# A change to a kernel

A Trainium2 kernel in raw Bass. Each change is traced through the code before it is run; then its result is given, and at the end why.

## The inputs

From the reference program:

~~~python
kernel_name = 'mk_adaln_d1_jaxref_r8_ed65a6'
_drawn_inputs = setup_inputs
def setup_inputs(seed: int=0):
    np.random.seed(seed)
    _w = jnp.asarray
    def _L0_attn_setup():
        import jax, jax.numpy as jnp
        import numpy as np
        H = 512
        D = H // 4
        key = jax.random.key(seed)
        k1, k2, k3, k4, k5 = jax.random.split(key, 5)
        x = jax.random.normal(k1, (4, 512, H), dtype=jnp.float32)
        s_in = 1.0 / np.sqrt(H)
        Wqkv = jax.random.normal(k2, (H, 3 * D), dtype=jnp.float32) * s_in
        bqkv = jax.random.normal(k3, (3 * D,), dtype=jnp.float32) * 0.01
        Wo = jax.random.normal(k4, (D, H), dtype=jnp.float32) * (1.0 / np.sqrt(D))
        bo = jax.random.normal(k5, (H,), dtype=jnp.float32) * 0.01
        return {'x': x, 'Wqkv': Wqkv, 'bqkv': bqkv, 'Wo': Wo, 'bo': bo}
    _L0_attn_in = _L0_attn_setup()
    def _L0_ffn_setup():
        import jax, jax.numpy as jnp
        import numpy as np
        NUM_EXPERTS = 4
        HIDDEN = 512
        RANK = 8
        ALPHA = 8.0
        SCALE = ALPHA / RANK
        key = jax.random.key(seed)
        ks = jax.random.split(key, 6)
        B, T, H, E, R = (4, 512, HIDDEN, NUM_EXPERTS, RANK)
        x = jax.random.normal(ks[0], (B, T, H), dtype=jnp.float32)
        W_up = jax.random.normal(ks[1], (H, H), dtype=jnp.float32) / np.sqrt(H)
        gate_w = jax.random.normal(ks[2], (E, H), dtype=jnp.float32) / np.sqrt(H)
        expert_bias = jnp.zeros((E,), dtype=jnp.float32)
        lora_A = jax.random.normal(ks[3], (E, R, H), dtype=jnp.float32) / np.sqrt(H)
        lora_B = jax.random.normal(ks[4], (E, H, R), dtype=jnp.float32) * 0.01
        return {'x': x, 'W_up': W_up, 'gate_w': gate_w, 'expert_bias': expert_bias, 'lora_A': lora_A, 'lora_B': lora_B}
    _L0_ffn_in = _L0_ffn_setup()
    _L0_c = _w((lambda *s: np.random.randn(*s).astype(np.float32) * 0.05)(4, 512))
    _L0_wmod = _w((lambda *s: np.random.randn(*s).astype(np.float32) * 0.05)(512, 6 * 512) * 512 ** (-0.5))
    _d = {'L0_attn_x': _L0_attn_in['x'], 'L0_attn_Wqkv': _L0_attn_in['Wqkv'], 'L0_attn_bqkv': _L0_attn_in['bqkv'], 'L0_attn_Wo': _L0_attn_in['Wo'], 'L0_attn_bo': _L0_attn_in['bo'], 'L0_ffn_W_up': _L0_ffn_in['W_up'], 'L0_ffn_gate_w': _L0_ffn_in['gate_w'], 'L0_ffn_expert_bias': _L0_ffn_in['expert_bias'], 'L0_ffn_lora_A': _L0_ffn_in['lora_A'], 'L0_ffn_lora_B': _L0_ffn_in['lora_B'], 'L0_c': _L0_c, 'L0_wmod': _L0_wmod}
    _x0 = _d['L0_attn_x']
    _d['L0_attn_x'] = jax.random.normal(jax.random.fold_in(jax.random.key(seed), 1), (4, 512, 512), dtype=_x0.dtype)
    del _x0
    return _d
def setup_inputs(seed=0):
    import zlib
    import numpy as np
    out = dict(_drawn_inputs(seed))
    spreads = {'L0_ffn_expert_bias': (0.0, 0.8)}
    factors = {'L0_attn_Wqkv': 2.671,
     'L0_attn_bqkv': 8.0,
     'L0_attn_Wo': 2.689,
     'L0_attn_bo': 8.0,
     'L0_ffn_gate_w': 8.0,
     'L0_ffn_lora_A': 8.0,
     'L0_ffn_lora_B': 8.0}
    for name, (base, spread) in spreads.items():
        noise = np.random.default_rng([zlib.crc32(name.encode()), seed]).standard_normal(out[name].shape)
        drawn = base * np.exp(spread * noise) if base else spread * noise
        out[name] = jnp.asarray(drawn.astype(out[name].dtype))
    for name, factor in factors.items():
        out[name] = (out[name] * factor).astype(out[name].dtype)
    return out
~~~

## The kernel

This version passes the check below. Parts that the changes do not touch are left out, as marked.

~~~python
from contextlib import ExitStack
import concourse.bass as bass
from concourse import mybir
ALU = mybir.AluOpType
ACT = mybir.ActivationFunctionType
AX_X = mybir.AxisListType.X
F32 = mybir.dt.float32
F32R = mybir.dt.float32r
P = 128
B = 4
T = 512
H = 512
D = 128
E = 4
R = 8
NT = T // P
NK = H // P
ER = E * R
# ... lines 19 to 47 stand in the diff
        if b == 1:
            order += [(f[1], "gate_row", "gb")]
# ... lines 50 to 69 left out
def adaln_block(nc: bass.Bass, x, wqkv, bqkv, wo, bo, wup, gate_w, expert_bias, lora_a, lora_b, c, wmod, out):
    place, earlier = psum_plan()
    with ExitStack() as ctx:
        def sb(name, shape, dt=F32):
            return ctx.enter_context(nc.sbuf_tensor(name, shape, dt))
        def sem(name):
# ... lines 76 to 95 stand in the diff
        gb_bc = sb("gb_bc", [P, 2, H])
        bo_bc = sb("bo_bc", [P, H])
        gabo = sb("gabo", [P, H])
        bqkv_col = sb("bqkv_col", [P, 3])
        qb_row = sb("qb_row", [2 * B, 3 * D])
# ... lines 101 to 104 left out
        stage = sb("stage", [P, NK, H])
        wqkv_hi = sb("wqkv_hi", [P, NK, 3 * D], F32R)
        wqkv_lo = sb("wqkv_lo", [P, NK, 3 * D], F32R)
# ... lines 108 to 116 left out
        xn1 = sb("xn1", [P, NT, H])
        xn2_p = sb("xn2_p", [P, NT, H])
# ... lines 119 to 128 left out
        v_lo = sb("v_lo", [P, NT, D], F32R)
# ... lines 130 to 142 stand in the diff
        rstd = sb("rstd", [P, 2, NT])
        shift = sb("shift", [P, 2, NT])
        row_max = sb("row_max", [P, NT])
        neg_max = sb("neg_max", [P, NT])
# ... lines 147 to 153 stand in the diff
        first_mod_in = {s: [sem(f"first_mod_in_{s}{kt}") for kt in range(NK)] for s in ("sa", "ca")}
# ... lines 155 to 159 left out
        gates_out = sem("gates_out")
# ... lines 161 to 168 stand in the diff
            gateA_psum gzw_hi_ready gzw_lo_ready loraB_rep_ready loraB_psum lb_hi_ready lb_ready
            fb_psum fb_hi_ready fb_rows_ready gzb_psum gzb_sum_ready gz_bias_ready
            ln1_stats ln1_aggr ln1_var ln1_rstd ln1_shift xn1_ready xn1_late_ready x1T_psum h1_hi h1_lo
# ... lines 172 to 176 left out
        S = {n: sem(n) for n in names}
        def at(*name):
# ... lines 179 to 186 stand in the diff
            return {
                "cT": ("silu_step", 4), "gateA": ("gzw_lo_ready", 1), "loraB": ("lb_ready", 1),
                "wupT": ("wup_lo_ready", b + 1), "qb_row": ("qb_row_ready", 1), "qb_col": ("qb_sum_ready", 1),
# ... lines 190 to 192 left out
                "V": ("v_lo_ready", b + 1), "S": ("p_ready", NT * b + i + 1), "PT": ("pt_lo", NT * b + i + 1),
                "O": ("o_lo_ready", b + 1), "Y": ("x2_ready", NT * b + i + 1),
# ... lines 195 to 201 stand in the diff
                engine.wait_ge(S["xn1_ready"], NT * b + t)
# ... lines 203 to 209 left out
        def _(sp):
# ... lines 211 to 241 left out
            sp.dma_start(raw["sb"][:], wmod_v[SECTION["sb"]]).then_inc(mod_in["sb"], 16)
            sp.dma_start(ga_rows[0:E, :], gate_w).then_inc(ga_rows_in, 16)
            sp.dma_start(ga_rows[E:GZ, :], lora_a.rearrange("e r h -> (e r) h")).then_inc(ga_rows_in, 16)
            for e in range(E):
                sp.dma_start(lora_b_raw[:, :, e * R:(e + 1) * R],
# ... lines 247 to 258 stand in the diff
            wait_used("cb")
            sp.dma_start(xs[:, 2], x_v[2]).then_inc(x_in[2], 16)
            wait_used("gb")
            sp.dma_start(xs[:, 3], x_v[3]).then_inc(x_in[3], 16)
# ... lines 263 to 278 left out
        def _(pe):
            def keep_warm(dst, n):
                for _ in range(n):
                    nc.tensor.matmul(dst[:, 0:P], ident[:], ident[:], start=True, stop=True)
            def open_bank(*name):
                before = earlier[name]
                if before is not None:
                    ready, count = emptied(*before)
                    pe.wait_ge(S[ready], count)
                return at(*name)
            def products(dst, pairs, first=True, last=True):
                total = 3 * len(pairs)
# ... lines 291 to 296 left out
            def modulation(s, kts=range(NK)):
                dst = open_bank("mod", s) if kts[0] == 0 else at("mod", s)
                for kt in kts:
                    if s in first_mod_in:
                        pe.wait_ge(first_mod_in[s][kt], 16)
                    elif kt == 0:
# ... lines 303 to 316 stand in the diff
                pe.wait_ge(S["gate_col_ready"], i + 1)
                for kt in range(NK):
                    mm = nc.tensor.transpose(dst[0:B, kt * P:(kt + 1) * P], gate_col[:, i, kt, :], ident[:])
                mm.then_inc(S["gate_row_psum"], 1)
            def qkv_shift_rows():
                dst = open_bank("qb_row")
                pe.wait_ge(S["sa_split_ready"], 2)
                for kt in range(NK):
                    both = sa_split[:, kt].rearrange("p a b -> p (a b)")
                    nc.tensor.matmul(dst[0:2 * B, 0:3 * D], both, wqkv_lo[:, kt, :], start=kt == 0, stop=False)
                    mm = nc.tensor.matmul(dst[0:2 * B, 0:3 * D], both, wqkv_hi[:, kt, :], start=False, stop=kt == NK - 1)
# ... lines 328 to 335 left out
            def first_x1_transposes(tiles):
                for t in tiles:
                    xn1_done(pe, 0, t + 1)
                    for kt in range(NK):
                        dst = open_bank("x1T", 0, kt) if t == 0 else at("x1T", 0, kt)
                        mm = nc.tensor.transpose(dst[:, t * P:(t + 1) * P], xn1[:, t, kt * P:(kt + 1) * P], ident[:])
                        if t == NT - 1:
                            mm.then_inc(S["x1T_psum"], 1)
            def x1_transposes(b):
                xn1_done(pe, b)
                for kt in range(NK):
                    dst = open_bank("x1T", b, kt)
# ... lines 348 to 361 stand in the diff
                                      first=kt == 0, last=kt == NK - 1)
# ... lines 363 to 398 left out
            def out_projection(b):
# ... lines 400 to 423 left out
            def gate_and_lora_a(b):
# ... lines 425 to 430 left out
                for kt in range(NK):
# ... lines 432 to 437 left out
                    mm = nc.tensor.matmul(dst[0:2 * GZ, :], w, h2lo[:, kt, :], start=False, stop=kt == NK - 1)
# ... lines 439 to 450 stand in the diff
                pe.wait_ge(S["zsel_ready"], 2 * b + 1)
# ... lines 452 to 473 left out
            def gate_transposes():
                dst = open_bank("gateA")
                pe.wait_ge(ga_rows_in, 32)
                for kt in range(NK):
                    mm = nc.tensor.transpose(dst[:, kt * GZ:(kt + 1) * GZ], ga_rows[:, kt * P:(kt + 1) * P],
                                             ident[0:GZ, 0:GZ])
                mm.then_inc(S["gateA_psum"], 1)
            def lora_b_transposes():
                dst = open_bank("loraB")
                pe.wait_ge(S["loraB_rep_ready"], 3)
                for kt in range(NK):
                    mm = nc.tensor.transpose(dst[0:ZROWS, kt * P:(kt + 1) * P],
                                             lora_b_rep[:, kt].rearrange("p a z -> p (a z)"), ident[:])
                mm.then_inc(S["loraB_psum"], 1)
            def w_up_transposes(kts):
# ... lines 489 to 522 left out
            modulation("ca", (1,))
# ... lines 524 to 559 stand in the diff
            for b in range(1, B):
# ... lines 561 to 613 left out
        def _(act):
            def h1_high(b, kts=range(NK)):
                for kt in kts:
                    act.wait_ge(S["x1T_psum"], NK * b + kt + 1)
                    if b == 0 and kt == 0:
                        act.wait_ge(S["modT_ready"], 1)
                    if b and kt == 0:
# ... lines 621 to 630 stand in the diff
                    if b:
# ... lines 632 to 656 left out
            def pt_high(b, tiles=range(NT)):
# ... lines 658 to 664 left out
            def o_high(b):
                act.wait_ge(S["O_psum"], b + 1)
                if b:
                    act.wait_ge(S["Y_psum"], NT * b)
                nc.scalar.activation(o_hi[:], at("O", b)[:], ACT.Copy).then_inc(S["o_hi_ready"], 1)
            def ln1_normalise(b):
                for t in range(NT):
# ... lines 672 to 679 stand in the diff
                act.wait_ge(wqkv_in[kt], 16)
                nc.scalar.activation(wqkv_hi[:, kt, :], raw["wqkv"][:, kt, 0:3 * D], ACT.Copy).then_inc(S["wqkv_hi_ready"], 1)
            def ln2_normalise(b, tiles=range(NT)):
                for t in tiles:
                    act.wait_ge(S["ln2_shift"], NT * b + t + 1)
                    if t == 0:
                        act.wait_ge(S["PT_psum"], NT * (b + 1))
                    nc.scalar.activation(xn2_p[:, t, :], xs[:, b, t, :], ACT.Identity, bias=shift[:, 1, t:t + 1],
                                         scale=rstd[:, 1, t:t + 1]).then_inc(S["xn2_ready"], 1)
# ... lines 689 to 705 left out
            def wo_high(b):
                act.wait_ge(S["wo_ga_ready"], b + 1)
                if b:
                    act.wait_ge(S["Y_psum"], NT * b)
                nc.scalar.activation(wo_hi[:], wo_ga[:], ACT.Copy).then_inc(S["wo_hi_ready"], 1)
# ... lines 711 to 723 left out
            def wup_high(kts):
                for kt in kts:
                    act.wait_ge(S["wupT_psum"], kt + 1)
                    nc.scalar.activation(wup_hi[:, kt, :], at("wupT", kt)[:], ACT.Copy).then_inc(S["wup_hi_ready"], 1)
            act.wait_ge(S["cT_psum"], 1)
# ... lines 729 to 772 stand in the diff
                o_high(b)
# ... lines 774 to 788 left out
        def _(dve):
            def ln1_stats(b, tiles):
                for t in tiles:
                    if b == 0:
                        dve.wait_ge(x0_in[t], 16)
                    elif t == 0:
                        dve.wait_ge(x_in[b], 16)
                        xn1_done(dve, b - 1)
                    nc.vector.bn_stats(stats[:, 0, t, :], xs[:, b, t, :]).then_inc(S["ln1_stats"], 1)
            def ln1_moments(b):
# ... lines 799 to 811 left out
            def first_ln1_normalise(tiles):
                for t in tiles:
                    dve.wait_ge(S["ln1_rstd"], t + 1)
                    nc.vector.tensor_scalar(xn1[:, t, :], xs[:, 0, t, :], moments[:, 0, t, 0:1], rstd[:, 0, t:t + 1],
                                            ALU.subtract, ALU.mult).then_inc(S["xn1_ready"], 1)
            def second_ln1_normalise():
                dve.wait_ge(S["ln1_rstd"], NT + 1)
                dve.wait_ge(S["x1T_psum"], NK)
# ... lines 820 to 828 stand in the diff
                dve.wait_ge(S["modT_ready"], 1 + ("ca", "cb").index(s))
            def split_sa():
                total = section("sa").rearrange("p (k b) -> p k b", k=NK)
                nc.vector.tensor_copy(sa_split[:, :, 0, :], total).then_inc(S["sa_split_ready"], 1)
                dve.wait_ge(S["sa_split_ready"], 1)
                nc.vector.tensor_tensor(sa_split[:, :, 1, :], total, sa_split[:, :, 0, :].bitcast(F32),
                                        ALU.subtract).then_inc(S["sa_split_ready"], 1)
            def split_sb():
                total = section("sb").rearrange("p (k b) -> p k b", k=NK).unsqueeze(2).to_broadcast([P, NK, 2, B])
                both = sb_wide[:, :, ZROWS:ZROWS + 4 * B].rearrange("p k (d a b) -> p k d a b", d=2, a=2)
                dve.wait_ge(S["pool_const"], 1)
                nc.vector.tensor_copy(both[:, :, :, 0, :], total).then_inc(S["sb_split_ready"], 1)
                dve.wait_ge(S["sb_split_ready"], 1)
                nc.vector.tensor_tensor(both[:, :, :, 1, :], total, both[:, :, :, 0, :].bitcast(F32),
                                        ALU.subtract).then_inc(S["sb_split_ready"], 1)
            def gate_columns(s):
                i = ("ga", "gb").index(s)
# ... lines 846 to 864 stand in the diff
                                        AX_X, ALU.add).then_inc(S["qb_sum_ready"], 1)
                dve.wait_ge(S["qb_sum_ready"], 1)
                dve.wait_ge(bqkv_in, 16)
                nc.vector.tensor_tensor(qb[:], qb_sum[:], bqkv_col[:].unsqueeze(2).to_broadcast([P, 3, B]),
                                        ALU.add).then_inc(S["qb_ready"], 1)
# ... lines 870 to 872 left out
                nc.vector.tensor_reduce(gz_sum[:], at("gzb")[0:2 * GZ, 0:2 * B].rearrange("p (a b) -> p b a", a=2),
                                        AX_X, ALU.add).then_inc(S["gzb_sum_ready"], 1)
# ... lines 875 to 882 left out
            def h1_low(b, kts=range(NK)):
                for kt in kts:
                    dve.wait_ge(S["h1_hi"], NK * b + kt + 1)
                    nc.vector.scalar_tensor_tensor(h1lo[:, kt, :], at("x1T", b, kt)[:], modT["ca"][:, kt, b:b + 1],
                                                   h1hi[:, kt, :].bitcast(F32), ALU.mult,
                                                   ALU.subtract).then_inc(S["h1_lo"], 1)
            def h2_low(b):
                for kt in range(NK):
                    dve.wait_ge(S["h2_hi"], NK * b + kt + 1)
                    nc.vector.scalar_tensor_tensor(h2lo[:, kt, :], at("x2T", b, kt)[:], modT["cb"][:, kt, b:b + 1],
                                                   h2hi[:, kt, :].bitcast(F32), ALU.mult,
                                                   ALU.subtract).then_inc(S["h2_lo"], 1)
# ... lines 895 to 898 left out
                    nc.vector.scalar_tensor_tensor(h2lo[:, kt, q], at("x2T", LAST, t)[:, kt * P:(kt + 1) * P],
                                                   modT["cb"][:, kt, LAST:B], h2hi[:, kt, q].bitcast(F32), ALU.mult,
                                                   ALU.subtract).then_inc(S["h2_lo"], 1)
            def qk_low(b):
                for j in range(2):
                    dve.wait_ge(S["qk_hi_ready"], 2 * b + j + 1)
                    nc.vector.scalar_tensor_tensor(qk_lo[:, j, :], at("qkv", b, j)[:], qb[:, j, b:b + 1],
                                                   qk_hi[:, j, :].bitcast(F32), ALU.add,
                                                   ALU.subtract).then_inc(S["qk_lo_ready"], 1)
            def v_low(b):
                dve.wait_ge(S["v_hi_ready"], b + 1)
                nc.vector.tensor_tensor(v_lo[:].rearrange("p t d -> p (t d)"), at("V", b)[:],
                                        v_hi[:].bitcast(F32).rearrange("p t d -> p (t d)"),
                                        ALU.subtract).then_inc(S["v_lo_ready"], 1)
            def maxima(b):
# ... lines 914 to 919 left out
            def pt_low(b, tiles=range(NT)):
                for t in tiles:
                    dve.wait_ge(S["pt_hi"], NT * b + t + 1)
                    q = slice(t * P, (t + 1) * P)
                    nc.vector.tensor_tensor(plo[:, :, q], at("PT", b, t)[:].rearrange("p (k q) -> p k q", k=NT),
                                            phi[:, :, q].bitcast(F32), ALU.subtract).then_inc(S["pt_lo"], 1)
            def inverse_sums(b):
                dve.wait_ge(S["p_ready"], NT * (b + 1))
                nc.vector.reciprocal(row_inv[:], row_sum[:]).then_inc(S["inv_ready"], 1)
            def o_low(b):
                dve.wait_ge(S["o_hi_ready"], b + 1)
                nc.vector.tensor_tensor(o_lo[:], at("O", b)[:], o_hi[:].bitcast(F32),
                                        ALU.subtract).then_inc(S["o_lo_ready"], 1)
            def residual(b, t):
# ... lines 934 to 937 left out
                nc.vector.scalar_tensor_tensor(xs[:, b, t, :], at("Y", b, t)[:], row_inv[:, t:t + 1],
                                               xs[:, b, t, :], ALU.mult, ALU.add).then_inc(S["x2_ready"], 1)
            def ln2_moments(b, t):
# ... lines 941 to 947 left out
                nc.vector.tensor_scalar(var_eps[:, 1, t:t + 1], moments[:, 1, t, 1:2], LN_EPS, None,
# ... lines 949 to 973 stand in the diff
                    dve.wait_ge(S["zT_psum"], b)
                else:
                    dve.wait_ge(S["pool_const"], 2)
                shifts = zst[:, :, ZROWS:ZROWS + 4 * B].bitcast(F32).rearrange("p t (k b) -> p t k b", k=4)
# ... lines 978 to 984 stand in the diff
                nc.vector.tensor_tensor(zst[:, :, ER:2 * ER], zm, zst[:, :, 0:ER].bitcast(F32),
                                        ALU.subtract).then_inc(S["zst_ready"], 1)
            def gate_ffn(b, t):
# ... lines 988 to 993 left out
                nc.vector.tensor_tensor(f_gb[:, n % 4, :], at("F", b, t)[:], gb_bc[:, b % 2, :],
                                        ALU.mult).then_inc(S["f_gb_ready"], 1)
            def wup_low(kts):
                for kt in kts:
# ... lines 998 to 1011 stand in the diff
            dve.wait_ge(S["silu_step"], 1)
            nc.vector.tensor_scalar(silu_tmp[:, 1, :], silu_tmp[:, 0, :], 1.0, None, ALU.add).then_inc(S["silu_step"], 1)
# ... lines 1014 to 1020 stand in the diff
# ... lines 1021 to 1026 left out
            ln1_stats(0, (3,))
# ... lines 1028 to 1037 stand in the diff
            for a in range(3):
# ... lines 1039 to 1073 stand in the diff
                pt_low(b)
# ... lines 1075 to 1114 left out
        def _(pool):
# ... lines 1116 to 1129 left out
            def output_weights(b):
# ... lines 1131 to 1134 left out
                else:
# ... lines 1136 to 1143 stand in the diff
                nc.gpsimd.tensor_tensor(wo_lo[:], wo_ga[:], wo_hi[:].bitcast(F32), ALU.subtract).then_inc(S["wo_lo_ready"], 1)
# ... lines 1145 to 1162 left out
                nc.gpsimd.tensor_tensor(wqkv_lo[:, kt, :], raw["wqkv"][:, kt, 0:3 * D], wqkv_hi[:, kt, :].bitcast(F32),
                                        ALU.subtract).then_inc(S["wqkv_lo_ready"], 1)
# ... lines 1165 to 1182 left out
                wqkv_low(kt)
# ... lines 1184 to 1200 stand in the diff
                ln2_deviation(b, (0, 1))
# ... lines 1202 to 1228 left out
~~~

## The check

Each version is built for the chip and then run in the instruction-level simulator with its race detector on. The run must end, and the outputs must be finite and agree with the reference within bounds. A version can fail by a data race, a semaphore race, a deadlock, NaN or inf, wrong values, a read of memory that it has not written, or a refusal by the build. The simulator fills memory that was never written with NaN and refuses most reads of bytes that still belong to an earlier tile.

## Change 1, to the kernel above

~~~diff
--- before.py
+++ after.py
@@ -19,29 +19,31 @@
 GZ = E + ER
 LAST = B - 1
 LN_EPS = 1e-5
+QUARTER = 32
 SCORE_SCALE = float(D) ** -0.5
 GATE_FLOOR = 0.25
 SEQ = ("ca", "sa", "ga", "sb", "cb", "gb")
 SECTION = {"sa": 0, "ca": 1, "ga": 2, "sb": 3, "cb": 4, "gb": 5}
-GATE_STEPS = 4
-Z_STEPS = 6
+GATE_STEPS = 3
+Z_STEPS = 7
 ZROWS = 3 * ER
-EQ_AT, FIRST_AT, ZM_AT = 160, 192, 256
+EQ_AT, FIRST_AT, ZM_AT = 288, 320, 352
 def psum_plan():
     order = [
         (5, "cT"), (6, "mod", "ca"), (0, "x1T", 0, 0), (1, "x1T", 0, 1), (2, "x1T", 0, 2), (3, "x1T", 0, 3),
-        (4, "qkv", 0, 0), (5, "qkv", 0, 1), (7, "qkv", 0, 2), (0, "mod", "sa"), (2, "mod", "ga"), (1, "qb_row"),
-        (3, "qb_col"), (6, "gateA"), (0, "loraB"),
-        (1, "S", 0, 0), (3, "S", 0, 1), (5, "S", 0, 2), (4, "S", 0, 3), (7, "V", 0), (2, "mod", "sb"), (1, "gate_row", "ga"),
-        (7, "PT", 0, 0), (6, "PT", 0, 1), (0, "PT", 0, 2), (3, "PT", 0, 3),
-        (5, "x1T", 1, 0), (4, "x1T", 1, 1), (1, "x1T", 1, 2), (2, "x1T", 1, 3),
-        (7, "O", 0), (5, "qkv", 1, 0), (4, "qkv", 1, 1), (1, "qkv", 1, 2), (2, "mod", "cb"),
-        (6, "Y", 0, 0), (0, "Y", 0, 1), (3, "Y", 0, 2), (7, "Y", 0, 3), (2, "mod", "gb"),
-        (6, "wupT", 0), (0, "wupT", 1), (3, "wupT", 2), (7, "wupT", 3),
-        (5, "x2T", 0, 0), (4, "x2T", 0, 1), (1, "x2T", 0, 2), (6, "x2T", 0, 3),
-        (0, "fb"), (3, "gzb"), (7, "gz", 0),
+        (6, "modT", "ca"), (4, "qkv", 0, 0), (5, "qkv", 0, 1), (7, "qkv", 0, 2), (6, "mod", "sa"), (0, "modT", "sa"),
+        (1, "qb_row"), (6, "mod", "ga"), (3, "qb_col"), (6, "modT", "ga"),
+        (1, "S", 0, 0), (3, "S", 0, 1), (0, "S", 0, 2), (2, "S", 0, 3), (4, "V", 0), (5, "mod", "sb"), (6, "gate_row", "ga"),
+        (7, "PT", 0, 0), (1, "PT", 0, 1), (3, "PT", 0, 2), (0, "PT", 0, 3), (5, "modT", "sb"),
+        (2, "x1T", 1, 0), (4, "x1T", 1, 1), (6, "x1T", 1, 2), (5, "x1T", 1, 3),
+        (7, "O", 0), (1, "qkv", 1, 0), (3, "qkv", 1, 1), (0, "qkv", 1, 2), (2, "mod", "cb"),
+        (7, "Y", 0, 0), (4, "Y", 0, 1), (6, "Y", 0, 2), (5, "Y", 0, 3), (2, "modT", "cb"),
+        (7, "wupT", 0), (4, "wupT", 1), (2, "mod", "gb"), (6, "wupT", 2), (5, "wupT", 3), (2, "modT", "gb"),
+        (2, "gateA"), (7, "loraB"),
+        (4, "x2T", 0, 0), (6, "x2T", 0, 1), (5, "x2T", 0, 2), (2, "x2T", 0, 3),
+        (7, "fb"), (1, "gzb"), (3, "gz", 0),
     ]
-    m, f = (5, 4, 1, 6, 2), (0, 3, 7)
+    m, f = (0, 1, 4, 6, 7), (5, 2, 3)
     for b in range(1, B):
         last = b == LAST
         order += [(m[t], "S", b, t) for t in range(NT)] + [(m[4], "V", b)]
@@ -76,20 +78,20 @@
             return ctx.enter_context(nc.semaphore(name))
         bank = [ctx.enter_context(nc.psum_tensor(f"bank{i}", [P, 512], F32)) for i in range(8)]
         ident = sb("ident", [P, P])
-        fold = sb("fold", [2 * GZ, GZ])
         low_rows = sb("low_rows", [P, 1])
         neg_half = sb("neg_half", [P, NT])
-        no_columns = sb("no_columns", [P, NK * B])
         first_wins = sb("first_wins", [P, NT, E])
         eb_col = sb("eb_col", [2 * GZ, 1])
         gz_sum = sb("gz_sum", [2 * GZ, B])
         gz_bias = sb("gz_bias", [2 * GZ, B])
         c_row = sb("c_row", [B, H])
         silu_tmp = sb("silu_tmp", [P, 3, NK * B])
+        silu_wide = sb("silu_wide", [P, NK, QUARTER])
+        mod_sum = sb("mod_sum", [P, len(SEQ), NK * B])
         modT = {s: sb(f"modT_{s}", [P, NK, B]) for s in ("ca", "cb")}
         sa_split = sb("sa_split", [P, NK, 2, B], F32R)
         sb_wide = sb("sb_wide", [P, NK, P], F32R)
-        gate_tmp = sb("gate_tmp", [P, 4, NK * B])
+        gate_tmp = sb("gate_tmp", [P, 3, NK * B])
         gate_col = sb("gate_col", [P, 2, NK, B])
         gates = sb("gates", [B, 2, H])
         ga_bc = sb("ga_bc", [P, 2, H])
@@ -130,13 +132,15 @@
         o_hi = sb("o_hi", [P, T], F32R)
         o_lo = sb("o_lo", [P, T], F32R)
         gz = sb("gz", [2 * GZ, T])
+        z_sum = sb("z_sum", [P, NT, GZ])
         z_arg = sb("z_arg", [P, NT, E])
         z_max = sb("z_max", [P, 2, NT])
         zst = sb("zst", [P, NT, P], F32R)
         zT = sb("zT", [P, T], F32R)
         f_gb = sb("f_gb", [P, 4, H])
-        lora_b_rep = f_gb[:, 0, 0:NK * ZROWS].rearrange("p (k a z) -> p k a z", k=NK, a=3)
-        fb_hi = f_gb[:, 1, :]
+        lora_b_rep = gabo[:, 0:NK * ZROWS].rearrange("p (k a z) -> p k a z", k=NK, a=3)
+        fb_hi = stage[:, 0, :]
+        mod_rows = gb_bc
         stats = sb("stats", [P, 2, NT, 6])
         moments = sb("moments", [P, 2, NT, 2])
         var_eps = sb("var_eps", [P, 2, NT])
@@ -147,7 +151,7 @@
         row_sum = sb("row_sum", [P, NT])
         row_inv = sb("row_inv", [P, NT])
         raw = {"ca": stage, "sa": xs[:, 2], "ga": xs[:, 3], "sb": stage, "cb": xs[:, 2], "gb": xs[:, 3],
-               "wup": xn1, "wqkv": xn2_p}
+               "wup": f_gb, "wqkv": xn2_p}
         c_in, bqkv_in, wo_in, ga_rows_in, lora_b_in, bo_in, eb_in, wup_in = map(
             sem, ("c_in", "bqkv_in", "wo_in", "ga_rows_in", "lora_b_in", "bo_in", "eb_in", "wup_in"))
         mod_in = {s: sem(f"mod_in_{s}") for s in ("ga", "gb", "sb", "cb")}
@@ -161,8 +165,8 @@
         stored = sem("stored")
         last_out_ready = sem("last_out_ready")
         names = """
-            const_ready zeros_ready pool_const eb_zero dve_const fold_ready silu_step cT_psum
-            mod_psum modT_ready
+            const_ready silu_zero pool_const eb_zero dve_const silu_step cT_psum
+            mod_psum mod_rows_ready modT_psum mod_sum_ready modT_ready
             sa_split_ready sb_split_ready gate_step gate_col_ready gate_row_psum gates_ready
             wqkv_hi_ready wqkv_lo_ready qb_row_psum qb_row_ready qb_col_psum qb_sum_ready qb_ready
             wup_hi_ready wup_lo_ready wo_ga_ready wo_hi_ready wo_lo_ready gabo_ready wupT_psum
@@ -179,8 +183,9 @@
             return bank[place[name]]
         def emptied(kind, *of):
             if kind == "mod":
-                return {"ca": ("modT_ready", 1), "sa": ("sa_split_ready", 2), "ga": ("gate_step", 1),
-                        "cb": ("modT_ready", 2), "sb": ("sb_split_ready", 2), "gb": ("gate_step", GATE_STEPS + 1)}[of[0]]
+                return "mod_rows_ready", SEQ.index(of[0]) + 1
+            if kind == "modT":
+                return "mod_sum_ready", SEQ.index(of[0]) + 1
             if kind == "gate_row":
                 return "gates_ready", ("ga", "gb").index(of[0]) + 1
             b, i = (*of, 0, 0)[:2]
@@ -195,7 +200,6 @@
                 "gz": ("gz_ready", b + 1), "zl": ("zst_ready", 2 * b + 2), "zT": ("zT_ready", b + 1),
                 "F": ("f_gb_ready", NT * b + i + 1),
             }[kind]
-        silu = silu_tmp[:, 0, :].rearrange("p (k b) -> p k b", k=NK)
         gates_dram = nc.dram_tensor("gates_dram", (2, B, H), F32).ap()
         def xn1_done(engine, b, t=NT):
             if b < 2:
@@ -247,12 +251,11 @@
                              lora_b[e].rearrange("(k p) r -> p k r", p=P)).then_inc(lora_b_in, 16)
             sp.wait_ge(S["eb_zero"], 1)
             sp.dma_start(eb_col[0:E, :], expert_bias.unsqueeze(1)).then_inc(eb_in, 16)
+            sp.dma_start(raw["wup"][:], wup.rearrange("(o p) h -> p o h", p=P)).then_inc(wup_in, 16)
             wait_used("sa")
             sp.dma_start(raw["cb"], wmod_v[SECTION["cb"]]).then_inc(mod_in["cb"], 16)
             wait_used("ga")
             sp.dma_start(raw["gb"], wmod_v[SECTION["gb"]]).then_inc(mod_in["gb"], 16)
-            sp.wait_ge(S["x1T_psum"], 2 * NK)
-            sp.dma_start(raw["wup"][:], wup.rearrange("(o p) h -> p o h", p=P)).then_inc(wup_in, 16)
             write_gate(0)
             spread_gate(0, 0)
             spread_gate(0, 1)
@@ -303,14 +306,17 @@
                         pe.wait_ge(mod_in[s], 16)
                     if s == "ca" and kt == 0:
                         pe.wait_ge(S["silu_step"], 4)
-                        pe.wait_ge(S["zeros_ready"], 1)
-                    if kt == 0:
-                        nc.tensor.matmul(dst[:, 0:NK * B], ident[:], no_columns[:], start=True, stop=False)
-                    for nt in range(NK):
-                        mm = nc.tensor.matmul(dst[:, nt * B:(nt + 1) * B], raw[s][:, kt, nt * P:(nt + 1) * P], silu[:, kt, :],
-                                              start=False, stop=kt == NK - 1 and nt == NK - 1)
+                    mm = nc.tensor.matmul(dst[kt * QUARTER:(kt + 1) * QUARTER, :], silu_wide[:, kt, :], raw[s][:, kt, :],
+                                          start=True, stop=True)
                 if kts[-1] == NK - 1:
                     mm.then_inc(S["mod_psum"], 1)
+            def modulation_columns(s):
+                i = SEQ.index(s)
+                pe.wait_ge(S["mod_rows_ready"], i + 1)
+                dst = open_bank("modT", s)
+                for nt in range(NK):
+                    mm = nc.tensor.transpose(dst[:, nt * P:(nt + 1) * P], mod_rows[:, i % 2, nt * P:(nt + 1) * P], ident[:])
+                mm.then_inc(S["modT_psum"], 1)
             def gate_to_rows(s):
                 i = ("ga", "gb").index(s)
                 dst = open_bank("gate_row", s)
@@ -348,14 +354,14 @@
                     for t in range(NT):
                         mm = nc.tensor.transpose(dst[:, t * P:(t + 1) * P], xn1[:, t, kt * P:(kt + 1) * P], ident[:])
                     mm.then_inc(S["x1T_psum"], 1)
-            def qkv(b, kts):
+            def qkv(b, kts, js=range(3)):
                 for kt in kts:
                     if b == 0:
                         pe.wait_ge(S["wqkv_hi_ready"], kt + 1)
                         pe.wait_ge(S["wqkv_lo_ready"], kt + 1)
                     pe.wait_ge(S["h1_hi"], NK * b + kt + 1)
                     pe.wait_ge(S["h1_lo"], NK * b + kt + 1)
-                    for j in range(3):
+                    for j in js:
                         f = slice(j * D, (j + 1) * D)
                         dst = open_bank("qkv", b, j) if kt == 0 else at("qkv", b, j)
                         mm = products(dst[:], [((wqkv_hi[:, kt, f], wqkv_lo[:, kt, f]), (h1hi[:, kt, :], h1lo[:, kt, :]))],
@@ -439,12 +445,10 @@
                 mm.then_inc(S["gz_psum"], 1)
             def z_to_tokens(b):
                 dst = open_bank("zl", b)
-                if b == 0:
-                    pe.wait_ge(S["fold_ready"], 1)
                 pe.wait_ge(S["gz_ready"], b + 1)
                 for t in range(NT):
-                    mm = nc.tensor.matmul(dst[:, t * GZ:(t + 1) * GZ], gz[:, t * P:(t + 1) * P], fold[:],
-                                          start=True, stop=True)
+                    mm = nc.tensor.transpose(dst[:, t * 2 * GZ:(t + 1) * 2 * GZ], gz[:, t * P:(t + 1) * P],
+                                             ident[0:2 * GZ, 0:2 * GZ])
                 mm.then_inc(S["zl_psum"], 1)
             def z_transposes(b):
                 dst = open_bank("zT", b)
@@ -524,36 +528,40 @@
             first_x1_transposes((2,))
             modulation("ca", (2, 3))
             first_x1_transposes((3,))
-            keep_warm(bank[4], 8)
+            modulation_columns("ca")
+            keep_warm(bank[4], 5)
             qkv(0, (0,))
-            modulation("sa", (0, 1))
+            modulation("sa")
             qkv(0, (1,))
-            modulation("sa", (2, 3))
-            qkv(0, (2, 3))
-            modulation("ga", (0, 1))
+            modulation_columns("sa")
+            qkv(0, (2,))
             qkv_shift_rows()
-            modulation("ga", (2, 3))
+            modulation("ga")
+            qkv(0, (3,), (0,))
             qkv_shift_columns()
-            gate_transposes()
-            lora_b_transposes()
+            qkv(0, (3,), (1, 2))
+            modulation_columns("ga")
             scores(0)
             v_transposes(0)
-            modulation("sb", (0, 1))
+            modulation("sb")
             gate_to_rows("ga")
             p_transposes(0)
-            modulation("sb", (2, 3))
+            modulation_columns("sb")
             x1_transposes(1)
             pv(0)
             qkv(1, (0,))
-            modulation("cb", (0, 1))
+            modulation("cb")
+            out_projection(0)
             qkv(1, (1,))
-            modulation("cb", (2, 3))
-            out_projection(0)
+            modulation_columns("cb")
+            w_up_transposes((0, 1))
             qkv(1, (2,))
-            modulation("gb", (0, 1))
+            modulation("gb")
+            w_up_transposes((2, 3))
             qkv(1, (3,))
-            modulation("gb", (2, 3))
-            w_up_transposes(range(NK))
+            modulation_columns("gb")
+            gate_transposes()
+            lora_b_transposes()
             x2_transposes(0)
             ffn_shift()
             gate_and_lora_a(0)
@@ -621,10 +629,12 @@
                         act.wait_ge(S["qkv_psum"], 3 * b)
                     nc.scalar.activation(h1hi[:, kt, :], at("x1T", b, kt)[:], ACT.Copy,
                                          scale=modT["ca"][:, kt, b:b + 1]).then_inc(S["h1_hi"], 1)
-            def gate_rows_evacuate(s):
-                i = ("ga", "gb").index(s)
-                act.wait_ge(S["gate_row_psum"], i + 1)
-                nc.scalar.activation(gates[:, i, :], at("gate_row", s)[0:B, :], ACT.Copy).then_inc(S["gates_ready"], 1)
+            def modulation_rows(s):
+                i = SEQ.index(s)
+                act.wait_ge(S["mod_psum"], i + 1)
+                if i >= 2:
+                    act.wait_ge(S["modT_psum"], i - 1)
+                nc.scalar.activation(mod_rows[:, i % 2, :], at("mod", s)[:], ACT.Copy).then_inc(S["mod_rows_ready"], 1)
             def qkv_evacuate(b):
                 for j in range(2):
                     act.wait_ge(S["qkv_psum"], 3 * b + j + 1)
@@ -672,8 +682,6 @@
                     act.wait_ge(S["ln1_shift"], NT * (b - 2) + t + 1)
                     if t == 0:
                         act.wait_ge(S["x1T_psum"], NK * b)
-                        if b == 2:
-                            act.wait_ge(S["wupT_psum"], NK)
                     nc.scalar.activation(xn1[:, t, :], xs[:, b, t, :], ACT.Identity, bias=shift[:, 0, t:t + 1],
                                          scale=rstd[:, 0, t:t + 1]).then_inc(S["xn1_late_ready"], 1)
             def wqkv_high(kt):
@@ -729,44 +737,47 @@
             nc.scalar.activation(silu_tmp[:, 0, :], at("cT")[:, 0:NK * B], ACT.Exp, scale=-1.0).then_inc(S["silu_step"], 1)
             wqkv_high(0)
             wqkv_high(1)
-            h1_high(0, (0,))
+            modulation_rows("ca")
             wqkv_high(2)
-            h1_high(0, (1,))
             wqkv_high(3)
-            h1_high(0, (2, 3))
+            h1_high(0)
+            modulation_rows("sa")
             act.wait_ge(S["qb_row_psum"], 1)
             nc.scalar.activation(qb_row[:], at("qb_row")[0:2 * B, 0:3 * D], ACT.Copy).then_inc(S["qb_row_ready"], 1)
+            modulation_rows("ga")
             qkv_evacuate(0)
             softmax(0, (0, 1, 2))
             v_evacuate(0)
             softmax(0, (3,))
-            gate_rows_evacuate("ga")
+            modulation_rows("sb")
+            pt_high(0)
+            h1_high(1)
+            wo_high(0)
+            o_high(0)
+            modulation_rows("cb")
+            ln2_normalise(0, (0, 1))
+            wup_high((0, 1))
+            ln2_normalise(0, (2,))
+            modulation_rows("gb")
+            ln2_normalise(0, (3,))
+            wup_high((2, 3))
+            qkv_evacuate(1)
             act.wait_ge(S["gateA_psum"], 1)
             nc.scalar.activation(gzw[:, :, 0, :], at("gateA")[:, 0:NK * GZ].rearrange("p (k g) -> p k g", k=NK),
                                  ACT.Copy).then_inc(S["gzw_hi_ready"], 1)
             act.wait_ge(S["loraB_psum"], 1)
             nc.scalar.activation(lbw[0:ZROWS, :], at("loraB")[0:ZROWS, :], ACT.Copy).then_inc(S["lb_hi_ready"], 1)
-            pt_high(0)
-            h1_high(1)
-            wo_high(0)
-            o_high(0)
-            ln2_normalise(0, (0, 1, 2))
-            qkv_evacuate(1)
-            ln2_normalise(0, (3,))
-            wup_high(range(NK))
             h2_high(0)
             wo_high(1)
-            ln1_normalise(2)
             act.wait_ge(S["fb_psum"], 1)
             nc.scalar.activation(fb_hi[ZROWS:P, :].bitcast(F32R), at("fb")[ZROWS:P, :], ACT.Copy).then_inc(S["fb_hi_ready"], 1)
             gz_evacuate(0)
+            ln1_normalise(2)
             for b in range(1, B):
                 last = b == LAST
                 softmax(b, (0, 1, 2))
                 v_evacuate(b)
                 softmax(b, (3,))
-                if b == 1:
-                    gate_rows_evacuate("gb")
                 if not last:
                     h1_high(b + 1)
                 pt_high(b)
@@ -820,9 +831,16 @@
                 for t in range(NT):
                     nc.vector.tensor_scalar(xn1[:, t, :], xs[:, 1, t, :], moments[:, 0, t, 0:1], rstd[:, 0, t:t + 1],
                                             ALU.subtract, ALU.mult).then_inc(S["xn1_ready"], 1)
+            def add_parts(s):
+                i = SEQ.index(s)
+                dve.wait_ge(S["modT_psum"], i + 1)
+                parts = at("modT", s)[:].rearrange("p (n k r) -> p n r k", n=NK, k=NK)[:, :, 0:B, :]
+                nc.vector.tensor_reduce(mod_sum[:, i, :].rearrange("p (n b) -> p n b", n=NK), parts, AX_X,
+                                        ALU.add).then_inc(S["mod_sum_ready"], 1)
             def section(s):
-                dve.wait_ge(S["mod_psum"], SEQ.index(s) + 1)
-                return at("mod", s)[:, 0:NK * B]
+                i = SEQ.index(s)
+                dve.wait_ge(S["mod_sum_ready"], i + 1)
+                return mod_sum[:, i, :]
             def scale_columns(s):
                 nc.vector.tensor_scalar(modT[s][:].rearrange("p k b -> p (k b)"), section(s), 1.0, None,
                                         ALU.add).then_inc(S["modT_ready"], 1)
@@ -846,19 +864,20 @@
                 total = section(s)
                 if i:
                     dve.wait_ge(S["gate_col_ready"], 1)
-                raw_gate = gate_tmp[:, 3, :]
-                nc.vector.tensor_copy(raw_gate, total).then_inc(S["gate_step"], 1)
-                dve.wait_ge(S["gate_step"], GATE_STEPS * i + 1)
-                nc.vector.scalar_tensor_tensor(gate_tmp[:, 0, :], raw_gate, -1.0, raw_gate, ALU.mult,
+                nc.vector.scalar_tensor_tensor(gate_tmp[:, 0, :], total, -1.0, total, ALU.mult,
                                                ALU.max).then_inc(S["gate_step"], 1)
-                nc.vector.tensor_scalar(gate_tmp[:, 1, :], raw_gate, 0.0, 2.0, ALU.is_ge,
+                nc.vector.tensor_scalar(gate_tmp[:, 1, :], total, 0.0, 2.0, ALU.is_ge,
                                         ALU.mult).then_inc(S["gate_step"], 1)
-                dve.wait_ge(S["gate_step"], GATE_STEPS * i + 3)
+                dve.wait_ge(S["gate_step"], GATE_STEPS * i + 2)
                 nc.vector.tensor_scalar(gate_tmp[:, 2, :], gate_tmp[:, 0, :], GATE_FLOOR, None,
                                         ALU.max).then_inc(S["gate_step"], 1)
                 dve.wait_ge(S["gate_step"], GATE_STEPS * (i + 1))
                 nc.vector.scalar_tensor_tensor(gate_col[:, i].rearrange("p k b -> p (k b)"), gate_tmp[:, 1, :], -1.0,
                                                gate_tmp[:, 2, :], ALU.add, ALU.mult).then_inc(S["gate_col_ready"], 1)
+            def gate_rows_evacuate(s):
+                i = ("ga", "gb").index(s)
+                dve.wait_ge(S["gate_row_psum"], i + 1)
+                nc.vector.tensor_copy(gates[:, i, :], at("gate_row", s)[0:B, :]).then_inc(S["gates_ready"], 1)
             def qkv_shift():
                 dve.wait_ge(S["qb_col_psum"], 1)
                 nc.vector.tensor_reduce(qb_sum[:], at("qb_col")[:, 0:3 * 2 * B].rearrange("p (j a b) -> p j b a", j=3, a=2),
@@ -949,25 +968,27 @@
                                         ALU.add).then_inc(S["ln2_var"], 1)
             def choose_expert(b):
                 done = Z_STEPS * b
-                zl = at("zl", b)[:, 0:NT * GZ].rearrange("p (t g) -> p t g", t=NT)
+                zl = at("zl", b)[:, 0:NT * 2 * GZ].rearrange("p (t a g) -> p t a g", t=NT, a=2)
                 equal = at("zl", b)[:, EQ_AT:EQ_AT + NT * E].rearrange("p (t e) -> p t e", t=NT)
                 first = at("zl", b)[:, FIRST_AT:FIRST_AT + NT * E].rearrange("p (t e) -> p t e", t=NT)
                 zm = at("zl", b)[:, ZM_AT:ZM_AT + NT * ER].rearrange("p (t z) -> p t z", t=NT)
                 dve.wait_ge(S["zl_psum"], b + 1)
-                nc.vector.reduce_max(z_max[:, 0, :], zl[:, :, 0:E], AX_X).then_inc(S["z_step"], 1)
+                nc.vector.tensor_reduce(z_sum[:], zl.rearrange("p t a g -> p t g a"), AX_X, ALU.add).then_inc(S["z_step"], 1)
                 dve.wait_ge(S["z_step"], done + 1)
-                nc.vector.tensor_tensor(equal, zl[:, :, 0:E], z_max[:, 0, :].unsqueeze(2).to_broadcast([P, NT, E]),
+                nc.vector.reduce_max(z_max[:, 0, :], z_sum[:, :, 0:E], AX_X).then_inc(S["z_step"], 1)
+                dve.wait_ge(S["z_step"], done + 2)
+                nc.vector.tensor_tensor(equal, z_sum[:, :, 0:E], z_max[:, 0, :].unsqueeze(2).to_broadcast([P, NT, E]),
                                         ALU.is_equal).then_inc(S["z_step"], 1)
-                dve.wait_ge(S["z_step"], done + 2)
+                dve.wait_ge(S["z_step"], done + 3)
                 nc.vector.tensor_tensor(first, equal, first_wins[:], ALU.mult).then_inc(S["z_step"], 1)
-                dve.wait_ge(S["z_step"], done + 3)
+                dve.wait_ge(S["z_step"], done + 4)
                 nc.vector.reduce_max(z_max[:, 1, :], first, AX_X).then_inc(S["z_step"], 1)
-                dve.wait_ge(S["z_step"], done + 4)
+                dve.wait_ge(S["z_step"], done + 5)
                 nc.vector.tensor_tensor(z_arg[:], first, z_max[:, 1, :].unsqueeze(2).to_broadcast([P, NT, E]),
                                         ALU.is_equal).then_inc(S["z_step"], 1)
-                dve.wait_ge(S["z_step"], done + 5)
+                dve.wait_ge(S["z_step"], done + 6)
                 nc.vector.tensor_tensor(zm.rearrange("p t (e r) -> p t e r", e=E),
-                                        zl[:, :, E:GZ].rearrange("p t (e r) -> p t e r", e=E),
+                                        z_sum[:, :, E:GZ].rearrange("p t (e r) -> p t e r", e=E),
                                         z_arg[:].unsqueeze(3).to_broadcast([P, NT, E, R]),
                                         ALU.mult).then_inc(S["z_step"], 1)
                 if b:
@@ -978,7 +999,7 @@
                 nc.vector.memset(shifts[:, :, :, b], -1.0).then_inc(S["zsel_ready"], 1)
                 if b:
                     nc.vector.memset(shifts[:, :, :, b - 1], 0.0).then_inc(S["zsel_ready"], 1)
-                dve.wait_ge(S["z_step"], done + 6)
+                dve.wait_ge(S["z_step"], done + 7)
                 twice = zst[:, :, 0:4 * ER].rearrange("p t (a s z) -> p t a s z", a=2, s=2)[:, :, :, 0, :]
                 nc.vector.tensor_copy(twice, zm.unsqueeze(2).to_broadcast([P, NT, 2, ER])).then_inc(S["zst_ready"], 1)
                 dve.wait_ge(S["zst_ready"], 2 * b + 1)
@@ -998,14 +1019,11 @@
                     dve.wait_ge(S["wup_hi_ready"], kt + 1)
                     nc.vector.tensor_tensor(wup_lo[:, kt, :], at("wupT", kt)[:], wup_hi[:, kt, :].bitcast(F32),
                                             ALU.subtract).then_inc(S["wup_lo_ready"], 1)
-            nc.vector.memset(no_columns[:], 0.0).then_inc(S["zeros_ready"], 1)
+            nc.vector.memset(silu_wide[:], 0.0).then_inc(S["silu_zero"], 1)
             nc.vector.memset(neg_half[:], -0.5).then_inc(S["dve_const"], 1)
             for e in range(E):
                 nc.vector.memset(first_wins[:, :, e], float(E - e)).then_inc(S["dve_const"], 1)
             nc.vector.memset(eb_col[:], 0.0).then_inc(S["eb_zero"], 1)
-            dve.wait_ge(S["const_ready"], 2)
-            nc.vector.tensor_tensor(fold[:], ident[0:2 * GZ, 0:GZ], ident[0:2 * GZ, GZ:2 * GZ],
-                                    ALU.add).then_inc(S["fold_ready"], 1)
             ln1_stats(0, (0,))
             first_ln1_aggregate(0)
             first_ln1_variance(0)
@@ -1014,7 +1032,9 @@
             dve.wait_ge(S["silu_step"], 2)
             nc.vector.reciprocal(silu_tmp[:, 2, :], silu_tmp[:, 1, :]).then_inc(S["silu_step"], 1)
             dve.wait_ge(S["silu_step"], 3)
-            nc.vector.tensor_tensor(silu_tmp[:, 0, :], at("cT")[:, 0:NK * B], silu_tmp[:, 2, :],
+            dve.wait_ge(S["silu_zero"], 1)
+            nc.vector.tensor_tensor(silu_wide[:, :, 0:B], at("cT")[:, 0:NK * B].rearrange("p (k b) -> p k b", k=NK),
+                                    silu_tmp[:, 2, :].rearrange("p (k b) -> p k b", k=NK),
                                     ALU.mult).then_inc(S["silu_step"], 1)
             ln1_stats(0, (1,))
             first_ln1_aggregate(1)
@@ -1028,10 +1048,12 @@
             first_ln1_aggregate(3)
             first_ln1_variance(3)
             first_ln1_normalise((2, 3))
+            add_parts("ca")
             scale_columns("ca")
             h1_low(0)
             ln1_stats(1, (0, 1, 2, 3))
             ln1_moments(1)
+            add_parts("sa")
             split_sa()
             second_ln1_normalise()
             dve.wait_ge(lora_b_in, 16 * E)
@@ -1039,35 +1061,47 @@
                 nc.vector.tensor_copy(lora_b_rep[:, :, a, :], lora_b_raw[:]).then_inc(S["loraB_rep_ready"], 1)
             qkv_shift()
             qk_low(0)
+            add_parts("ga")
             gate_columns("ga")
             maxima(0)
+            gate_rows_evacuate("ga")
             v_low(0)
+            pt_low(0)
+            add_parts("sb")
+            split_sb()
+            h1_low(1)
+            inverse_sums(0)
+            o_low(0)
+            residual(0, 0)
+            ln2_moments(0, 0)
+            residual(0, 1)
+            ln2_moments(0, 1)
+            add_parts("cb")
+            scale_columns("cb")
+            residual(0, 2)
+            ln2_moments(0, 2)
+            residual(0, 3)
+            ln2_moments(0, 3)
+            wup_low(range(NK))
+            ln1_stats(2, (0, 1, 2, 3))
+            ln1_moments(2)
+            qk_low(1)
+            add_parts("gb")
             dve.wait_ge(S["gzw_hi_ready"], 1)
             nc.vector.tensor_tensor(gzw[:, :, 1, :], at("gateA")[:, 0:NK * GZ].rearrange("p (k g) -> p k g", k=NK),
                                     gzw[:, :, 0, :].bitcast(F32), ALU.subtract).then_inc(S["gzw_lo_ready"], 1)
             dve.wait_ge(S["lb_hi_ready"], 1)
             nc.vector.tensor_tensor(lbw[2 * ER:ZROWS, :], at("loraB")[2 * ER:ZROWS, :],
                                     lbw[2 * ER:ZROWS, :].bitcast(F32), ALU.subtract).then_inc(S["lb_ready"], 1)
-            pt_low(0)
-            split_sb()
-            h1_low(1)
-            inverse_sums(0)
-            o_low(0)
-            scale_columns("cb")
-            for t in range(NT):
-                residual(0, t)
-                ln2_moments(0, t)
-            qk_low(1)
+            h2_low(0)
             gate_columns("gb")
-            ln1_stats(2, (0, 1, 2, 3))
-            ln1_moments(2)
-            wup_low(range(NK))
-            h2_low(0)
             ffn_shift_rows()
             gate_shift()
             for b in range(1, B):
                 last = b == LAST
                 maxima(b)
+                if b == 1:
+                    gate_rows_evacuate("gb")
                 v_low(b)
                 if not last:
                     h1_low(b + 1)
@@ -1136,8 +1170,11 @@
                     pool.wait_ge(S["wo_hi_ready"], b)
                     pool.wait_ge(S["wo_lo_ready"], b)
                 nc.gpsimd.tensor_tensor(wo_ga[:], wo_raw[:], ga_bc[:, b % 2, :], ALU.mult).then_inc(S["wo_ga_ready"], 1)
+            def output_bias(b):
                 if b:
                     pool.wait_ge(S["xb_ready"], NT * b)
+                else:
+                    pool.wait_ge(S["loraB_psum"], 1)
                 nc.gpsimd.tensor_tensor(gabo[:], bo_bc[:], ga_bc[:, b % 2, :], ALU.mult).then_inc(S["gabo_ready"], 1)
             def split_output_weights(b):
                 pool.wait_ge(S["wo_hi_ready"], b + 1)
@@ -1184,17 +1221,20 @@
             ln1_deviation(1)
             output_weights(0)
             split_output_weights(0)
+            output_bias(0)
             add_output_bias(0)
             ln2_deviation(0, range(NT))
             ln1_deviation(2)
             ln1_offset(2)
             output_weights(1)
+            output_bias(1)
             split_output_weights(1)
             for b in range(1, B):
                 last = b == LAST
                 add_output_bias(b)
                 if not last:
                     output_weights(b + 1)
+                    output_bias(b + 1)
                 if b + 2 < B:
                     ln1_deviation(b + 2)
                     ln1_offset(b + 2)
~~~

### Trace

1. Hunks in order.
- Constants and `psum_plan`: `QUARTER` is new, `GATE_STEPS` 3, `Z_STEPS` 7, the zl offsets move, "modT" entries join the plan, and gateA and loraB move behind wupT.
- Buffers: `fold` and `no_columns` go. `silu_wide`, `mod_sum` and `z_sum` come. `lora_b_rep` moves to `gabo`, `fb_hi` to `stage[:, 0, :]`, `mod_rows` aliases `gb_bc`, and raw "wup" moves to `f_gb`.
- Semaphores and `emptied`: `mod_rows_ready`, `modT_psum`, `mod_sum_ready` and `silu_zero` are added.
- SP: the wup load is issued early, and its `x1T_psum` wait goes.
- PE: modulation makes rows by quadrant, then `modulation_columns`; z uses transposes; the sequence is reordered.
- ACT: `modulation_rows` is added, gate rows leave for DVE, the b == 2 wait in `ln1_normalise` goes, order changes.
- DVE: `add_parts`, `gate_rows_evacuate` and the 7-step `choose_expert` come, order changes.
- Pool: `output_bias` is split off and waits `loraB_psum` for batch 0.

2. Modulation matmul: is it legal and fully written? `dst[kt * QUARTER:(kt + 1) * QUARTER, :]` starts at 0, 32, 64, 96. The stationary operand is [128, 32], the moving one [128, 512], and the output is one 2 KiB bank on one quadrant. Each `start=True` clears only its own quadrant, as the Trainium skill's PSUM page states for the zero region. The 28 spare columns come from `nc.vector.memset(silu_wide[:], 0.0)`. The four real ones are written after `dve.wait_ge(S["silu_zero"], 1)`, and PE waits `silu_step` 4. All 128 rows are defined.

3. Are the sums laid out correctly? The transpose puts row 32k+r of column block n at column n*128+32k+r. `"p (n k r) -> p n r k"` cut to r 0..3 and reduced over k gives [n, b], the old `nt * B` order. The values close.

4. `mod_rows` slots: ca 0, sa 1, ga 0. For i = 2 ACT waits `modT_psum` 1, so ca's transposes are done. For i = 5 it waits 4, covering sb in slot 1. A gb spread into `gb_bc` depends on gate values whose chain passes `modT_psum` 6, though the SP lines for it are left out.

5. `f_gb` as raw wup: its next writer is `gate_ffn`, on F results that use the split wup. Those come after every wup transpose in PE order, and MATMULs complete in order. With `xn1` no longer holding wup, removing the `wupT_psum` wait in `ln1_normalise` leaves its `x1T_psum` wait to guard xn1.

6. zl columns: 4 * 72 = 288, then 288..303, 320..335, 352..479, all inside 512. The steps count sum 1, max 2, equal 3, first 4, max 5, arg 6, zm 7, and the last wait is done + 7. The gate steps are 2 + 1 = 3 and match. SBUF growth is 512 + 384 + 576 bytes less about 270, which is small, and the total cannot be formed from the printed lines.

7. PE early banks. Mod sa reopens bank 6 on `mod_sum_ready` 1, from DVE's `add_parts("ca")`. ModT sa takes bank 0 on `h1_lo` 1. Mod ga takes bank 6 on `mod_rows_ready` 2. S 0 2 takes bank 0 on `mod_sum_ready` 2. Gate_row ga takes bank 6 on `mod_sum_ready` 3, which DVE reaches before `maxima(0)`. X1T 1 3 takes bank 5 on `mod_sum_ready` 4, after `pt_low(0)`. None of these waits on something later in its own queue.

8. `gabo` now holds the LoRA copies. DVE writes 4 * 96 = 384 columns, and PE reads them in `lora_b_transposes`. Pool overwrites them in `output_bias(0)` after `pool.wait_ge(S["loraB_psum"], 1)`. That orders the overwrite against the read, so there is no race. Can the wait be met in time?

9. What needs `output_bias(0)`? Pool's order is `output_weights(0)`, `split_output_weights(0)`, `output_bias(0)`, `add_output_bias(0)`, `ln2_deviation(0, ...)`. The gated bias is part of the attention residual, so it must be in xs before the second layer norm's statistics. Its completion is `xb_ready`, counted NT per batch. The bodies of `add_output_bias`, `residual` and the statistics in `ln2_moments` have left-out lines, so both placements of the wait are taken below.

10. When does PE reach the LoRA transposes? Its order is `out_projection(0)`, `qkv(1, (1,))`, `modulation_columns("cb")`, `w_up_transposes((0, 1))`, `qkv(1, (2,))`, `modulation("gb")`, `w_up_transposes((2, 3))`, `qkv(1, (3,))`, `modulation_columns("gb")`, `gate_transposes()`, `lora_b_transposes()`. The plan gives wupT 0 bank 7, whose previous holder is `(7, "Y", 0, 0)`. `emptied("Y", 0, 0)` is `x2_ready` 1. WupT 1 is on bank 4 after Y 0 1, so `x2_ready` 2. WupT 2 on bank 6 needs 3, and wupT 3 on bank 5 needs 4.

11. First placement: `residual(0, 0)` waits for `xb_ready`, as the name and the read of `xs` suggest. DVE stops there with `x2_ready` 0. PE stops at wupT 0 wanting 1. Pool stops at `output_bias(0)` wanting `loraB_psum` 1, which PE issues later. The cycle is Pool on PE, PE on DVE, DVE on Pool.

12. Second placement: the residual goes ahead and the bias is added after it. `x2_ready` reaches 1, and DVE enters `ln2_moments(0, 0)`. Those statistics need the biased row, so DVE waits for Pool before `residual(0, 1)`. PE then stops at wupT 1 wanting 2. The cycle is the same, one tile later.

13. Could another loraB increment open it? `loraB_psum` has one producer, at the end of `lora_b_transposes`. That call also opens bank 7 after `("wupT", 0)`, so it needs `wup_lo_ready` 1. DVE issues `wup_low(range(NK))` only after all four residuals of batch 0, so the late position is bound a second time. In the old code the gabo product had no such wait, and loraB was transposed before `scores(0)`.

14. Remaining places. `fb_hi` in `stage[:, 0, :]` follows the sb modulation, which is long past. DVE's `gate_rows_evacuate("gb")` sits after `maxima(1)`; its PE counterpart is in left-out lines. ACT `wup_high((0, 1))` also waits behind `ln2_normalise(0, (0, 1))`, which hangs with the rest.

15. Weighing. Arithmetic, offsets and the other aliases hold up. The wait added in `output_bias(0)` sits upstream of batch 0's layer norm, while its producer sits behind banks that batch 0's residuals must empty. This holds on every schedule, since each engine's waits are taken in queue order. The doubt is only the unseen wait lines around `xb_ready`. The forecast is a deadlock in batch 0 around the out projection.

Verdict before the run: it deadlocks (chance of passing: 5 in 100).

### Result

The version failed with a data race.

~~~text
RaceCondition: Single-core race (core 0)
READ(wqkv_lo) without proper synchronization with prior op WRITE(wqkv_lo) which is Pool instruction #19, but this READ is only synchronized with Pool instructions through #18.
Prior Instruction I-2457 :  PL TensorTensor wait:S[wqkv_hi_ready]>=4 out=[dt.float32r@wqkv_lo_set+1152:[[1536, 128], [1, 384]]] in=[dt.float32@xn2_p_set+1536:[[2048, 128], [1, 384]], dt.float32@wqkv_hi_set+1152:[[1536, 128], [1, 384]]] op=AluOpType.subtract  update:S[wqkv_lo_ready]++1
Current Instruction I-269 :  PE Matmult out=[dt.float32@bank1_set:[[512, 8], [1, 384]]] in=[dt.float32r@wqkv_lo_set+1152:[[1536, 128], [1, 384]], dt.float32r@sa_split_set+24:[[32, 128], [1, 8]]] start_tensor_calc=False stop_tensor_calc=False tile_size=(128, 32) tile_position=(0, 0) 
~~~

## Trying a fix

PE I-269 reads wqkv_lo at +1152, which is 3 * 384, hence kt = 3, into bank1 from sa_split: the first matmul of that step in qkv_shift_rows. Its writer, Pool I-2457, waits wqkv_hi_ready 4. For its operands, the function waits only sa_split_ready. Formerly qkv(0, (2, 3)) came first and waited both weight counts to 4; now only qkv(0, (2,)) precedes it, so PE has counted 3. Moving kt 3 behind the call set off the race. Waits for NK on both counters inside the function keep the new order. A hidden second fault is likely, as steps 11 and 12 argue: output_bias(0) waits for loraB_psum, but that producer follows work needing batch 0's biased residuals. Placing lora_b_rep in zT, filled only after later PE transposes, permits dropping that Pool wait.

~~~diff
--- before.py
+++ after.py
@@ -139,5 +139,5 @@
         zT = sb("zT", [P, T], F32R)
         f_gb = sb("f_gb", [P, 4, H])
-        lora_b_rep = gabo[:, 0:NK * ZROWS].rearrange("p (k a z) -> p k a z", k=NK, a=3)
+        lora_b_rep = zT[:, 0:NK * ZROWS].bitcast(F32).rearrange("p (k a z) -> p k a z", k=NK, a=3)
         fb_hi = stage[:, 0, :]
         mod_rows = gb_bc
@@ -327,4 +327,6 @@
             def qkv_shift_rows():
                 dst = open_bank("qb_row")
+                pe.wait_ge(S["wqkv_hi_ready"], NK)
+                pe.wait_ge(S["wqkv_lo_ready"], NK)
                 pe.wait_ge(S["sa_split_ready"], 2)
                 for kt in range(NK):
@@ -1174,6 +1176,4 @@
                 if b:
                     pool.wait_ge(S["xb_ready"], NT * b)
-                else:
-                    pool.wait_ge(S["loraB_psum"], 1)
                 nc.gpsimd.tensor_tensor(gabo[:], bo_bc[:], ga_bc[:, b % 2, :], ALU.mult).then_inc(S["gabo_ready"], 1)
             def split_output_weights(b):
~~~

Count 4 on both weight counters covers every slice the shift rows read, and its producers need nothing later from PE. zT has 512 columns against the 384 needed, takes no new SBUF, and is refilled from a PSUM result behind the LoRA transposes. Pool can then add batch 0's bias without waiting for PE's late work. Risks are an unseen early write to zT, the bitcast view, or another fault in the large reorder; passing seems more likely than not. Chance of passing: 72 in 100.

The patched version was refused by the build.

~~~text
DOES NOT COMPILE: [INTERNAL_ERROR] [NCC_INLA001] Unhandled exception with message: === BIR verification failed ===
Reason: Instruction output is consumed by FP32r matmult I-760 but is not rounded to FP32r
Instruction: I-1835
Opcode: TensorCopy
Instruction Source: (TensorCopy: I-1835)Source Kernel "kernel:"File "kernel.py",line 1063
Output index: 0
Argument AP:
Access Pattern: [[512,128],[96,4],[1,32]]
Offset: 0
Memory Location: {zT}@SB<0,213408>(128x2048)#Internal DebugInfo: <zT||[128, 512]>
[cut]
~~~

### A second try, on top of the first

The first try never reached the race detector, so its two wait repairs remain untested; its choice of zT was wrong. The message, cut at the end, names TensorCopy I-1835 writing zT at offset 0 with [[96,4],[1,32]]: the copies into lora_b_rep. FP32r matmult I-760 consumes zT, and the build demands rounded output there. The bitcast(F32) view avoided rounding, while rounding would lose the low part that lbw must keep. The copies need F32 space of 4 * 96 columns, free until lora_b_transposes and separate from gabo. stage[:, 0, :] is an F32 buffer, idle after modulation("sb"), and fb_hi overwrites it only after ACT waits loraB_psum. The copies therefore move behind gate_rows_evacuate("ga"), with mod_psum 4 ordering them after PE's reads.

~~~diff
--- before.py
+++ after.py
@@ -139,5 +139,5 @@
         zT = sb("zT", [P, T], F32R)
         f_gb = sb("f_gb", [P, 4, H])
-        lora_b_rep = zT[:, 0:NK * ZROWS].bitcast(F32).rearrange("p (k a z) -> p k a z", k=NK, a=3)
+        lora_b_rep = stage[:, 0, 0:NK * ZROWS].rearrange("p (k a z) -> p k a z", k=NK, a=3)
         fb_hi = stage[:, 0, :]
         mod_rows = gb_bc
@@ -1059,7 +1059,4 @@
             split_sa()
             second_ln1_normalise()
-            dve.wait_ge(lora_b_in, 16 * E)
-            for a in range(3):
-                nc.vector.tensor_copy(lora_b_rep[:, :, a, :], lora_b_raw[:]).then_inc(S["loraB_rep_ready"], 1)
             qkv_shift()
             qk_low(0)
@@ -1068,4 +1065,8 @@
             maxima(0)
             gate_rows_evacuate("ga")
+            dve.wait_ge(S["mod_psum"], SEQ.index("sb") + 1)
+            dve.wait_ge(lora_b_in, 16 * E)
+            for a in range(3):
+                nc.vector.tensor_copy(lora_b_rep[:, :, a, :], lora_b_raw[:]).then_inc(S["loraB_rep_ready"], 1)
             v_low(0)
             pt_low(0)
~~~

The copies now write a plain F32 buffer, so the rounding rule should not apply. The mod_psum wait is met by PE before the gate rows that DVE has already awaited, so no new cycle arises, and fb_hi stays ordered behind loraB_psum. The kt 3 waits and the freed Pool order remain. Risks are a left-out alias of stage or lora_b_raw and further faults of the reorder hidden behind the first race; passing is moderately likely. Chance of passing: 71 in 100.

The patched version passed the check.

The last patched version passed the check and was not run on a chip. It cures the race by covering kt = 3; its high wait only restates order that the low wait brings, since Pool reads `wqkv_hi` first. The `mod_psum` wait before the moved copies likewise restates order: PE issues the gate rows behind `modulation("sb")`, and `gate_rows_evacuate("ga")` has already waited for them. No run tested the `loraB_psum` removal or the move of the copies alone, so the cycle stays likely. That `stage` was free rested on left-out lines. It gives up the early LoRA copies and `lora_b_rep` in `gabo`; `xn1[:, 0]` after x1T of batch 1 may be another place, since ACT waits for `loraB_psum` before `ln1_normalise(2)` writes it again.

## Why change 1 failed

The rule comes from the message and the code: a read of what another engine wrote needs a wait that covers the write, either its own or one earlier in its queue. Before the change, the kt = 3 trip of `qkv(0, (2, 3))` made the waits, and PE's queue order carried them to the shift rows. The Trainium skill's overview says that engines run independently and that unsynchronized access to the same memory is a hazard. A chip could therefore read unfinished low weights and give wrong query, key and value shifts (not run).

The refusal of the first try adds a rule of the build: the output of a TensorCopy that the build takes an FP32r matmult to consume must be rounded to FP32r. Here the F32 view did not exempt the TensorCopy into `zT`, although the values of the copies were meant for the LoRA transposes alone.

The trace in hindsight. Step 7 left the gap. What it says of the banks is not what failed: it walked PE's new order for banks only. No step asked which operand waits `qkv_shift_rows` had inherited. The hunk that puts `qkv(0, (3,), (0,))` after the shift rows, together with the function's four-trip loop over `wqkv_lo`, showed the gap.

The forecast in step 15 was wrong: it named a deadlock, and the run met a data race. The race lies before `scores(0)`, while the proposed cycle starts around `w_up_transposes((0, 1))`, so the race is met first even if the cycle exists. "This holds on every schedule" overstated a case that steps 9, 11 and 12 built on two assumed wait placements.

That cycle is likely real but was never seen in a run: the race stopped the first one. The patched version does not have it, since the `loraB_psum` wait is gone from `output_bias` and the copies sit in `stage[:, 0, :]`. PE's late LoRA position remains.

To carry over. When a reorder on one engine moves a call ahead of another, list every operand slice the moved call reads and find which earlier call's semaphore wait covered the last slice. Here kt = 3 needed `wqkv_lo_ready` at 4, and only 3 had been waited for.
